# A change to a kernel

A Trainium2 kernel in Tile. Each change is traced through the code before it is run; then its result is given, and at the end why.

## The inputs

From the reference program:

~~~python
kernel_name = 'mk_seq_preln_d2_jaxref_r4_5d5b9b'
~~~

The reference program's inputs, by name, type and shape:

~~~text
L0_attn_x: float32 [8, 1024, 256]
L0_attn_Wq: float32 [256, 256]
L0_attn_bq: float32 [256]
L0_attn_Wk: float32 [256, 256]
L0_attn_bk: float32 [256]
L0_attn_Wv: float32 [256, 256]
L0_attn_bv: float32 [256]
L0_attn_Wp: float32 [256, 256]
L0_attn_bp: float32 [256]
L0_ffn_gate_w: float32 [8, 256]
L0_ffn_w_up: float32 [8, 768, 256]
L0_ffn_w_down: float32 [8, 256, 384]
L0_ffn_sg_gate: float32 [384, 256]
L0_ffn_sg_up: float32 [384, 256]
L0_ffn_sg_down: float32 [256, 384]
L1_attn_Wq: float32 [256, 256]
L1_attn_bq: float32 [256]
L1_attn_Wk: float32 [256, 256]
L1_attn_bk: float32 [256]
L1_attn_Wv: float32 [256, 256]
L1_attn_bv: float32 [256]
L1_ffn_weight: float32 [256, 256]
L1_ffn_alpha: float32 [1]
L1_ffn_bias: float32 [256]
~~~

## The kernel

This version passes the check below.

~~~python
from contextlib import ExitStack
import concourse.bass as bass
import concourse.tile as tile
from concourse import mybir
from concourse.masks import make_identity
from concourse._compat import with_exitstack
F32 = mybir.dt.float32
U32 = mybir.dt.uint32
AF = mybir.ActivationFunctionType
ALU = mybir.AluOpType
AX = mybir.AxisListType
PSUM = bass.MemoryType.PSUM
B, S, D = 8, 1024, 256
H, HD = 16, 16
NT = S // 128
NE = 8
HALF = 384
NF = HALF // 128
EPS = 1e-5
BIG = 1e30
BQ0, BK0, BQ1, BK1, ALPHA, NCOL = 0, 4, 6, 10, 12, 13
BV0, BP0, BV1, BT1 = 0, 1, 2, 3
@with_exitstack
def seq_kernel(
    ctx: ExitStack,
    tc: tile.TileContext,
    x_in: bass.AP,
    wq0: bass.AP,
    wk0: bass.AP,
    wv0: bass.AP,
    wp0: bass.AP,
    gate: bass.AP,
    w_up: bass.AP,
    w_down: bass.AP,
    wq1: bass.AP,
    wk1: bass.AP,
    wv1: bass.AP,
    wt1: bass.AP,
    cols: bass.AP,
    rows: bass.AP,
    out: bass.AP,
):
    nc = tc.nc
    const = ctx.enter_context(tc.tile_pool(name="const", bufs=1))
    work = ctx.enter_context(tc.tile_pool(name="work", bufs=1))
    small = ctx.enter_context(tc.tile_pool(name="small", bufs=2))
    ps_s = ctx.enter_context(tc.tile_pool(name="ps_s", bufs=4, space=PSUM))
    ps_t = ctx.enter_context(tc.tile_pool(name="ps_t", bufs=2, space=PSUM))
    ps_o = ctx.enter_context(tc.tile_pool(name="ps_o", bufs=2, space=PSUM))
    def psum_s():
        return ps_s.tile([128, 512], F32, tag="s", name="pss")
    def psum_t():
        return ps_t.tile([128, 512], F32, tag="t", name="pst")
    def psum_o():
        return ps_o.tile([128, 512], F32, tag="o", name="pso")
    def load_x(b):
        x = work.tile([128, NT, D], F32, tag="x", name="x", bufs=2)
        src = x_in[b].rearrange("(t p) d -> p t d", p=128)
        for i in range(4):
            nc.sync.dma_start(x[:, 2 * i : 2 * i + 2, :], src[:, 2 * i : 2 * i + 2, :])
        return x
    def resident(src, name):
        t = const.tile(list(src.shape), F32, name=name)
        nc.sync.dma_start(t, src)
        return t
    x_next = load_x(0)
    wq = [resident(wq0, "wq0_sb")]
    wk = [resident(wk0, "wk0_sb")]
    wv = [resident(wv0, "wv0_sb")]
    cols_sb = resident(cols, "cols_sb")
    rows_sb = const.tile([128, 4, D], F32, name="rows_sb")
    nc.sync.dma_start(rows_sb, rows.partition_broadcast(128))
    wp_sb = resident(wp0, "wp0_sb")
    gate_sb = resident(gate, "gate_sb")
    up_sb, down_sb = [], []
    for e in range(NE + 1):
        up_sb.append(resident(w_up[e], f"up{e}_sb"))
        down_sb.append(resident(w_down[e], f"down{e}_sb"))
    wq.append(resident(wq1, "wq1_sb"))
    wk.append(resident(wk1, "wk1_sb"))
    wv.append(resident(wv1, "wv1_sb"))
    wt_sb = resident(wt1, "wt1_sb")
    ident = const.tile([128, 128], F32, name="ident")
    make_identity(nc, ident)
    ones = const.tile([128, 128], F32, name="ones")
    nc.gpsimd.memset(ones, 1.0)
    neg_half = const.tile([128, NT], F32, name="neg_half")
    nc.gpsimd.memset(neg_half, -0.5)
    iota8 = const.tile([128, NE], F32, name="iota8")
    nc.gpsimd.iota(
        iota8, [[1, NE]], base=0, channel_multiplier=0, allow_small_or_imprecise_dtypes=True
    )
    mask0 = const.tile([128, 384], F32, name="mask0")
    nc.gpsimd.memset(mask0, 0.0)
    nc.gpsimd.affine_select(
        out=mask0[:, 0:128], in_=mask0[:, 0:128], compare_op=ALU.is_ge, fill=-BIG,
        base=0, pattern=[[1, 128]], channel_multiplier=-1,
    )
    nc.gpsimd.affine_select(
        out=mask0[:, 256:384], in_=mask0[:, 256:384], compare_op=ALU.is_ge, fill=-BIG,
        base=0, pattern=[[-1, 128]], channel_multiplier=1,
    )
    mask_mid = const.tile([128, 384], F32, name="mask_mid")
    nc.gpsimd.memset(mask_mid, 0.0)
    nc.gpsimd.memset(mask_mid[64:128, 128:192], -BIG)
    nc.gpsimd.memset(mask_mid[0:64, 320:384], -BIG)
    mask_edge = const.tile([128, 384], F32, name="mask_edge")
    nc.gpsimd.memset(mask_edge, 0.0)
    nc.gpsimd.memset(mask_edge[0:64, 128:256], -BIG)
    nc.gpsimd.memset(mask_edge[64:128, 256:384], -BIG)
    def ternary():
        part = small.tile([128, 1], F32, tag="tern", name="part")
        nc.vector.tensor_reduce(part, wt_sb, AX.XY, ALU.add, apply_absolute_value=True)
        ps = psum_o()
        nc.tensor.matmul(ps[:, 0:1], lhsT=ones, rhs=part, start=True, stop=True)
        mean = small.tile([128, 1], F32, tag="mean", name="mean")
        nc.vector.tensor_scalar(mean, ps[:, 0:1], 1.0 / (D * D), None, ALU.mult)
        delta = small.tile([128, 2], F32, tag="delta", name="delta")
        nc.vector.tensor_scalar(delta[:, 0:1], mean, 0.7, None, ALU.mult)
        nc.vector.tensor_scalar(delta[:, 1:2], mean, -0.7, None, ALU.mult)
        alpha = cols_sb[:, ALPHA : ALPHA + 1]
        for c in range(2):
            neg = small.tile([128, D], F32, tag="ao", name="neg")
            w = wt_sb[:, c, :]
            nc.vector.tensor_scalar(neg, w, delta[:, 1:2], alpha, ALU.is_lt, ALU.mult)
            nc.vector.tensor_scalar(w, w, delta[:, 0:1], alpha, ALU.is_gt, ALU.mult)
            nc.vector.tensor_tensor(w, w, neg, ALU.subtract)
    def norm_transposed(x, key_order):
        stats = small.tile([128, NT, 6], F32, tag="stats", name="stats")
        mv = small.tile([128, NT, 2], F32, tag="mv", name="mv")
        for j in range(NT):
            nc.vector.bn_stats(stats[:, j, :], x[:, j, :])
            nc.vector.bn_aggr(mv[:, j, :], stats[:, j, :])
        var = small.tile([128, NT], F32, tag="var", name="var")
        nc.vector.tensor_scalar(var, mv[:, :, 1], EPS, None, ALU.add)
        rstd = small.tile([128, NT], F32, tag="rstd", name="rstd")
        nc.gpsimd.tensor_tensor(rstd, var, neg_half, ALU.pow)
        xnT = work.tile([128, 2, S], F32, tag="xnT", name="xnT")
        for jp in range(NT // 2):
            ps = psum_t()
            pv = ps.rearrange("p (c j t) -> p c j t", c=2, j=2)
            for jj in range(2):
                j = 2 * jp + jj
                xn = small.tile([128, D], F32, tag="xn", name="xn")
                nc.vector.tensor_scalar(
                    xn, x[:, j, :], mv[:, j, 0:1], rstd[:, j : j + 1], ALU.subtract, ALU.mult
                )
                for c in range(2):
                    nc.tensor.transpose(pv[:, c, jj, :], xn[:, c * 128 : (c + 1) * 128], ident)
            pc = ps.rearrange("p (c t) -> p c t", c=2)
            if not key_order:
                pieces = [(0, 256, jp * 256)]
            elif jp == 0:
                pieces = [(0, 64, 0), (64, 256, 128)]
            elif jp == NT // 2 - 1:
                pieces = [(0, 192, 832), (192, 256, 64)]
            else:
                pieces = [(0, 256, jp * 256 + 64)]
            for lo, hi, to in pieces:
                nc.scalar.copy(xnT[:, :, to : to + hi - lo], pc[:, :, lo:hi])
        return xnT
    def qkv(xnT, layer):
        scale = 1.0 / 16.0 if layer == 0 else 0.25
        bq, bk, bv = ((BQ0, BK0, BV0), (BQ1, BK1, BV1))[layer]
        q = work.tile([128, 2, 2, S], F32, tag="q", name="q")
        k = work.tile([128, 2, S], F32, tag="k", name="k")
        v = work.tile([128, NT, H, HD + 1], F32, tag="v", name="v")
        nc.gpsimd.memset(v[:, :, :, HD : HD + 1], 1.0)
        for c in range(2):
            f = slice(c * 128, (c + 1) * 128)
            for half in range(2):
                t = slice(half * 512, (half + 1) * 512)
                for par in range(2):
                    ps = psum_s()
                    for kc in range(2):
                        nc.tensor.matmul(
                            ps, lhsT=wq[layer][:, kc, par, f], rhs=xnT[:, kc, t],
                            start=(kc == 0), stop=(kc == 1),
                        )
                    if layer == 0:
                        pieces = [(0, 512, half * 512)]
                    elif half == 0:
                        pieces = [(0, 128, 0), (128, 192, 960), (192, 512, 128)]
                    else:
                        pieces = [(0, 512, 448)]
                    i = bq + par * 2 + c
                    for lo, hi, to in pieces:
                        nc.vector.tensor_scalar(
                            q[:, par, c, to : to + hi - lo], ps[:, lo:hi],
                            cols_sb[:, i : i + 1], scale, ALU.add, ALU.mult,
                        )
                ps = psum_s()
                for kc in range(2):
                    nc.tensor.matmul(
                        ps, lhsT=wk[layer][:, kc, f], rhs=xnT[:, kc, t],
                        start=(kc == 0), stop=(kc == 1),
                    )
                nc.scalar.activation(
                    k[:, c, t], ps, AF.Identity, bias=cols_sb[:, bk + c : bk + c + 1], scale=1.0
                )
        bvv = rows_sb[:, bv, :].rearrange("p (h d) -> p h d", h=H)
        for j in range(NT):
            ps = psum_o()
            for kc in range(2):
                nc.tensor.matmul(
                    ps[:, 0:D], lhsT=xnT[:, kc, j * 128 : (j + 1) * 128], rhs=wv[layer][:, kc, :],
                    start=(kc == 0), stop=(kc == 1),
                )
            nc.vector.tensor_tensor(
                v[:, j, :, 0:HD], ps[:, 0:D].rearrange("p (h d) -> p h d", h=H), bvv, ALU.add
            )
        return q, k, v
    copies = [0]
    def spread_copy(dst, src):
        copies[0] += 1
        if copies[0] % 2:
            nc.vector.tensor_copy(dst, src)
        else:
            nc.scalar.copy(dst, src)
    def runs(tiles):
        found = []
        for n, kt in enumerate(tiles):
            if found and found[-1][1] + found[-1][2] == kt * 128:
                found[-1][2] += 128
            else:
                found.append([n * 128, kt * 128, 128])
        return found
    def scores(q, k, qt, tiles, mask, heads):
        nmax = small.tile([128, len(heads), 3], F32, tag="nmax", name="nmax", bufs=3)
        got = []
        for i, h in enumerate(heads):
            c, r, par = h // 8, (h % 8) // 2, h % 2
            rs = slice(32 * r, 32 * r + 32)
            qs = q[rs, par, c, qt * 128 : (qt + 1) * 128]
            parts = [tiles[n : n + 4] for n in range(0, len(tiles), 4)]
            pss, ps_p = [], []
            for part in parts:
                ps = psum_s()
                for at, key, n in runs(part):
                    nc.tensor.matmul(
                        ps[:, at : at + n], lhsT=qs, rhs=k[rs, c, key : key + n],
                        start=True, stop=True,
                    )
                pss.append(ps)
            if mask is not None:
                n = 128 * len(tiles)
                p = work.tile([128, 512], F32, tag="p", name="p", bufs=5)
                nc.vector.tensor_tensor_reduce(
                    out=p[:, 0:n], in0=pss[0][:, 0:n], in1=mask, scale=-1.0, scalar=3e38,
                    op0=ALU.add, op1=ALU.min, accum_out=nmax[:, i, 0:1],
                )
                nc.scalar.activation(
                    p[:, 0:n], p[:, 0:n], AF.Exp, bias=nmax[:, i, 0:1], scale=-1.0
                )
                ps_p.append(p)
            else:
                for m, ps in enumerate(pss):
                    nc.vector.tensor_reduce(
                        nmax[:, i, 1 + m : 2 + m], ps, AX.X, ALU.max, negate=True
                    )
                nc.vector.tensor_tensor(
                    nmax[:, i, 0:1], nmax[:, i, 1:2], nmax[:, i, 2:3], ALU.min
                )
                for ps in pss:
                    p = work.tile([128, 512], F32, tag="p", name="p", bufs=5)
                    nc.scalar.activation(p, ps, AF.Exp, bias=nmax[:, i, 0:1], scale=1.0)
                    ps_p.append(p)
            got.append((h, parts, ps_p))
        return got
    def weighted(po, v, got):
        for h, parts, ps_p in got:
            for m, (part, p) in enumerate(zip(parts, ps_p)):
                n = len(part)
                pt = psum_t()
                for i in range(n):
                    nc.tensor.transpose(
                        pt[:, i * 128 : (i + 1) * 128], p[:, i * 128 : (i + 1) * 128], ident
                    )
                pT = work.tile([128, 512], F32, tag="pT", name="pT", bufs=3)
                spread_copy(pT[:, 0 : n * 128], pt[:, 0 : n * 128])
                for i, kt in enumerate(part):
                    nc.tensor.matmul(
                        po[:, h, :], lhsT=pT[:, i * 128 : (i + 1) * 128], rhs=v[:, kt, h, :],
                        start=(m == 0 and i == 0),
                        stop=(m == len(parts) - 1 and i == n - 1),
                    )
    ORDER = [8 * c + 2 * r + par for c in range(2) for par in range(2) for r in range(4)]
    def attention(q, k, v, plan, finish):
        waiting = None
        outs = {}
        def drain(qt, first, last, got):
            if first:
                outs[qt] = psum_o()
            po = outs[qt][:, 0 : H * (HD + 1)].rearrange("p (h d) -> p h d", h=H)
            weighted(po, v, got)
            if last:
                rsum = small.tile([128, H, 1], F32, tag="rsum", name="rsum")
                nc.vector.reciprocal(rsum, po[:, :, HD : HD + 1])
                ao = small.tile([128, D], F32, tag="ao", name="ao")
                nc.vector.tensor_tensor(
                    ao.rearrange("p (h d) -> p h d", h=H), po[:, :, 0:HD],
                    rsum.to_broadcast([128, H, HD]), ALU.mult,
                )
                del outs[qt]
                finish(qt, ao)
        for qt, tiles, mask in plan:
            size = 4 if mask is not None else 1
            for n in range(0, H, size):
                got = scores(q, k, qt, tiles, mask, ORDER[n : n + size])
                if waiting is not None:
                    drain(*waiting)
                waiting = (qt, n == 0, n + size == H, got)
        drain(*waiting)
    def attention0(x):
        xnT = norm_transposed(x, False)
        bp = rows_sb[:, BP0, :].unsqueeze(1).to_broadcast([128, NT, D])
        nc.gpsimd.tensor_tensor(x, x, bp, ALU.add)
        q, k, v = qkv(xnT, 0)
        def finish(qt, ao):
            pt = psum_t()
            for c in range(2):
                nc.tensor.transpose(
                    pt[:, c * 128 : (c + 1) * 128], ao[:, c * 128 : (c + 1) * 128], ident
                )
            aoT = small.tile([128, D], F32, tag="aoT", name="aoT")
            nc.scalar.copy(aoT, pt[:, 0:D])
            ps = psum_o()
            for c in range(2):
                nc.tensor.matmul(
                    ps[:, 0:D], lhsT=aoT[:, c * 128 : (c + 1) * 128], rhs=wp_sb[:, c, :],
                    start=(c == 0), stop=(c == 1),
                )
            nc.vector.tensor_tensor(x[:, qt, :], ps[:, 0:D], x[:, qt, :], ALU.add)
        plan = []
        for qt in range(NT):
            lo, hi = max(0, qt - 1), min(NT, qt + 2)
            at = (lo - qt + 1) * 128
            plan.append((qt, list(range(lo, hi)), mask0[:, at : at + (hi - lo) * 128]))
        attention(q, k, v, plan, finish)
    def experts0(x):
        xnT = norm_transposed(x, False)
        pl = psum_o()
        for j in range(NT):
            for kc in range(2):
                nc.tensor.matmul(
                    pl[:, j * NE : (j + 1) * NE], lhsT=xnT[:, kc, j * 128 : (j + 1) * 128],
                    rhs=gate_sb[:, kc, :], start=(kc == 0), stop=(kc == 1),
                )
        lg = small.tile([128, NT, NE], F32, tag="lg", name="lg", bufs=1)
        nc.vector.tensor_copy(lg.rearrange("p t e -> p (t e)"), pl[:, 0 : NT * NE])
        top = small.tile([128, NT, 8], F32, tag="top", name="top", bufs=1)
        idx = small.tile([128, NT, 8], U32, tag="idx", name="idx", bufs=1)
        for j in range(NT):
            nc.vector.max(top[:, j, :], lg[:, j, :])
            nc.vector.max_index(idx[:, j, :], top[:, j, :], lg[:, j, :])
        idf = small.tile([128, NT, 2], F32, tag="idf", name="idf", bufs=1)
        nc.vector.tensor_copy(idf, idx[:, :, 0:2])
        w = small.tile([128, NT, 2], F32, tag="w", name="w", bufs=1)
        ex = small.tile([128, NT, 1], F32, tag="ex", name="ex", bufs=1)
        den = small.tile([128, NT, 1], F32, tag="den", name="den", bufs=1)
        nc.vector.tensor_tensor(ex, top[:, :, 1:2], top[:, :, 0:1], ALU.subtract)
        nc.scalar.activation(ex, ex, AF.Exp)
        nc.vector.tensor_scalar(den, ex, 1.0, 2.0, ALU.add, ALU.mult)
        nc.vector.reciprocal(w[:, :, 0:1], den)
        nc.vector.tensor_tensor(w[:, :, 1:2], w[:, :, 0:1], ex, ALU.mult)
        comb = small.tile([128, NT, NE], F32, tag="comb", name="comb", bufs=1)
        sec = small.tile([128, NT, NE], F32, tag="sec", name="sec", bufs=1)
        io = iota8.unsqueeze(1).to_broadcast([128, NT, NE])
        for n, to in ((0, comb), (1, sec)):
            nc.vector.tensor_tensor(
                to, io, idf[:, :, n : n + 1].to_broadcast([128, NT, NE]), ALU.is_equal
            )
            nc.vector.tensor_tensor(
                to, to, w[:, :, n : n + 1].to_broadcast([128, NT, NE]), ALU.mult
            )
        nc.vector.tensor_tensor(comb, comb, sec, ALU.add)
        def up(e, half):
            t = slice(half * 512, (half + 1) * 512)
            hs = []
            for fc in range(NF):
                pair = []
                for part in range(2):
                    ps = psum_s()
                    f0 = part * HALF + fc * 128
                    for kc in range(2):
                        nc.tensor.matmul(
                            ps, lhsT=up_sb[e][:, kc, f0 : f0 + 128], rhs=xnT[:, kc, t],
                            start=(kc == 0), stop=(kc == 1),
                        )
                    pair.append(ps)
                th = work.tile([128, 512], F32, tag="th", name="th", bufs=2)
                nc.scalar.activation(th, pair[0], AF.Tanh, scale=0.5)
                h = work.tile([128, 512], F32, tag="h", name="h", bufs=4)
                nc.vector.scalar_tensor_tensor(h, th, 1.0, pair[0], ALU.add, ALU.mult)
                nc.vector.tensor_tensor(h, h, pair[1], ALU.mult)
                hs.append(h)
            return hs
        def down(e, half, hs):
            for jj in range(4):
                j = half * 4 + jj
                ps = psum_o()
                for fc in range(NF):
                    nc.tensor.matmul(
                        ps[:, 0:D], lhsT=hs[fc][:, jj * 128 : (jj + 1) * 128],
                        rhs=down_sb[e][:, fc, :], start=(fc == 0), stop=(fc == NF - 1),
                    )
                by = 0.5 if e == NE else comb[:, j, e : e + 1]
                nc.vector.scalar_tensor_tensor(
                    x[:, j, :], ps[:, 0:D], by, x[:, j, :], ALU.mult, ALU.add
                )
        for e in range(NE + 1):
            for half in range(2):
                down(e, half, up(e, half))
    def attention1(x):
        xnT = norm_transposed(x, True)
        q, k, v = qkv(xnT, 1)
        def finish(qt, ao):
            if 0 < qt < NT - 1:
                nc.vector.tensor_tensor(x[:, qt, :], x[:, qt, :], ao, ALU.add)
            else:
                low, high = (0, NT - 1) if qt == 0 else (NT - 1, 0)
                for t, ps in ((low, slice(0, 64)), (high, slice(64, 128))):
                    nc.vector.tensor_tensor(x[ps, t, :], x[ps, t, :], ao[ps, :], ALU.add)
        plan = [(0, list(range(NT)), None)]
        for qt in range(1, NT - 1):
            plan.append((qt, [0, qt, qt + 1], mask_mid))
        plan.append((NT - 1, [0, 1, NT - 1], mask_edge))
        attention(q, k, v, plan, finish)
    def ternary1(x, b):
        xnT = norm_transposed(x, False)
        bt = rows_sb[:, BT1, :].unsqueeze(1).to_broadcast([128, NT, D])
        nc.gpsimd.tensor_tensor(x, x, bt, ALU.add)
        dst = out[b].rearrange("(t p) d -> p t d", p=128)
        for j in range(NT):
            ps = psum_o()
            for kc in range(2):
                nc.tensor.matmul(
                    ps[:, 0:D], lhsT=xnT[:, kc, j * 128 : (j + 1) * 128], rhs=wt_sb[:, kc, :],
                    start=(kc == 0), stop=(kc == 1),
                )
            nc.vector.tensor_tensor(x[:, j, :], ps[:, 0:D], x[:, j, :], ALU.add)
            if j % 2:
                nc.sync.dma_start(dst[:, j - 1 : j + 1, :], x[:, j - 1 : j + 1, :])
    for b in range(B):
        x = x_next
        if b + 1 < B:
            x_next = load_x(b + 1)
        attention0(x)
        if b == 0:
            ternary()
        experts0(x)
        attention1(x)
        ternary1(x, b)
def _laid_out(i):
    import numpy as np
    def kxn(w):
        return np.ascontiguousarray(w.T.reshape(w.shape[1] // 128, 128, w.shape[0]).transpose(1, 0, 2))
    odd = (np.arange(D) // HD) % 2 == 1
    def by_parity(w):
        t = kxn(w)
        a = np.zeros((128, 2, 2, D), w.dtype)
        a[:, :, 0, ~odd] = t[:, :, ~odd]
        a[:, :, 1, odd] = t[:, :, odd]
        return a
    up = np.concatenate(
        [i["L0_ffn_w_up"], np.concatenate([i["L0_ffn_sg_gate"], i["L0_ffn_sg_up"]])[None]]
    )
    down = np.concatenate([i["L0_ffn_w_down"], i["L0_ffn_sg_down"][None]])
    cols = np.zeros((NCOL, 128), np.float32)
    for at_q, at_k, bq, bk in (
        (BQ0, BK0, i["L0_attn_bq"], i["L0_attn_bk"]),
        (BQ1, BK1, i["L1_attn_bq"], i["L1_attn_bk"]),
    ):
        for par in range(2):
            row = np.zeros(D, np.float32)
            row[odd == (par == 1)] = bq[odd == (par == 1)]
            cols[at_q + 2 * par : at_q + 2 * par + 2] = row.reshape(2, 128)
        cols[at_k : at_k + 2] = bk.reshape(2, 128)
    cols[ALPHA] = np.broadcast_to(i["L1_ffn_alpha"], (128,))
    return {
        "x": np.ascontiguousarray(i["L0_attn_x"]),
        "wq0": by_parity(i["L0_attn_Wq"]),
        "wk0": kxn(i["L0_attn_Wk"]),
        "wv0": kxn(i["L0_attn_Wv"]),
        "wp0": kxn(i["L0_attn_Wp"]),
        "gate": kxn(i["L0_ffn_gate_w"]),
        "w_up": np.stack([kxn(w) for w in up]),
        "w_down": np.stack([kxn(w) for w in down]),
        "wq1": by_parity(i["L1_attn_Wq"]),
        "wk1": kxn(i["L1_attn_Wk"]),
        "wv1": kxn(i["L1_attn_Wv"]),
        "wt1": kxn(i["L1_ffn_weight"]),
        "cols": np.ascontiguousarray(cols.T),
        "rows": np.stack(
            [i["L0_attn_bv"], i["L0_attn_bp"], i["L1_attn_bv"], i["L1_ffn_bias"]]
        ),
    }
def kernel(**inputs):
    import numpy as _np
    import concourse.bacc as _bacc
    import concourse.tile as _tile
    from concourse import mybir as _mybir
    from concourse.bass_utils import run_bass_kernel_spmd as _run
    laid = _laid_out({n: _np.asarray(a) for n, a in inputs.items()})
    nc = _bacc.Bacc("TRN2", target_bir_lowering=False, num_devices=1)
    arrays, args = {}, []
    for name, a in laid.items():
        arrays[f"in_{name}_dram"] = a
        args.append(
            nc.dram_tensor(
                f"in_{name}_dram", a.shape, _mybir.dt.from_np(a.dtype), kind="ExternalInput"
            ).ap()
        )
    args.append(nc.dram_tensor("out_0_dram", (B, S, D), F32, kind="ExternalOutput").ap())
    with _tile.TileContext(nc) as tc:
        seq_kernel(tc, *args)
    r = _run(nc, [arrays], core_ids=[0])
    return r.results[0]["out_0_dram"]
~~~

## The check

Each version is built for the chip and then run in the instruction-level simulator with its race detector on. The run must end, and the outputs must be finite and agree with the reference within bounds. A version can fail by a data race, a semaphore race, a deadlock, NaN or inf, wrong values, a read of memory that it has not written, or a refusal by the build. The simulator fills memory that was never written with NaN and refuses most reads of bytes that still belong to an earlier tile. Tile gives a tile its slot at its first write; tiles of one tag take their slots in the order in which the code first writes them, while other ready work may be reordered; a deadlock over slots is found when the kernel is built.

## Change 1, to the kernel above

~~~diff
--- before.py
+++ after.py
@@ -18,7 +18,7 @@
 NF = HALF // 128
 EPS = 1e-5
 BIG = 1e30
-BQ0, BK0, BQ1, BK1, ALPHA, NCOL = 0, 4, 6, 10, 12, 13
+BQ0, BK0, BQ1, BK1, ALPHA, SQ, SK, NCOL = 0, 2, 6, 8, 12, 13, 17, 19
 BV0, BP0, BV1, BT1 = 0, 1, 2, 3
 @with_exitstack
 def seq_kernel(
@@ -44,8 +44,9 @@
     const = ctx.enter_context(tc.tile_pool(name="const", bufs=1))
     work = ctx.enter_context(tc.tile_pool(name="work", bufs=1))
     small = ctx.enter_context(tc.tile_pool(name="small", bufs=2))
-    ps_s = ctx.enter_context(tc.tile_pool(name="ps_s", bufs=4, space=PSUM))
-    ps_t = ctx.enter_context(tc.tile_pool(name="ps_t", bufs=2, space=PSUM))
+    stream = ctx.enter_context(tc.tile_pool(name="stream", bufs=3))
+    ps_s = ctx.enter_context(tc.tile_pool(name="ps_s", bufs=3, space=PSUM))
+    ps_t = ctx.enter_context(tc.tile_pool(name="ps_t", bufs=3, space=PSUM))
     ps_o = ctx.enter_context(tc.tile_pool(name="ps_o", bufs=2, space=PSUM))
     def psum_s():
         return ps_s.tile([128, 512], F32, tag="s", name="pss")
@@ -63,6 +64,12 @@
         t = const.tile(list(src.shape), F32, name=name)
         nc.sync.dma_start(t, src)
         return t
+    def expert_weights(e):
+        up = stream.tile(list(w_up[e].shape), F32, tag="up", name="up_sb")
+        nc.sync.dma_start(up, w_up[e])
+        down = stream.tile(list(w_down[e].shape), F32, tag="down", name="down_sb")
+        nc.sync.dma_start(down, w_down[e])
+        return up, down
     x_next = load_x(0)
     wq = [resident(wq0, "wq0_sb")]
     wk = [resident(wk0, "wk0_sb")]
@@ -72,10 +79,6 @@
     nc.sync.dma_start(rows_sb, rows.partition_broadcast(128))
     wp_sb = resident(wp0, "wp0_sb")
     gate_sb = resident(gate, "gate_sb")
-    up_sb, down_sb = [], []
-    for e in range(NE + 1):
-        up_sb.append(resident(w_up[e], f"up{e}_sb"))
-        down_sb.append(resident(w_down[e], f"down{e}_sb"))
     wq.append(resident(wq1, "wq1_sb"))
     wk.append(resident(wk1, "wk1_sb"))
     wv.append(resident(wv1, "wv1_sb"))
@@ -108,6 +111,15 @@
     nc.gpsimd.memset(mask_edge, 0.0)
     nc.gpsimd.memset(mask_edge[0:64, 128:256], -BIG)
     nc.gpsimd.memset(mask_edge[64:128, 256:384], -BIG)
+    maxima = {}
+    for par in range(2):
+        for n in range(2):
+            maxima[par, n] = const.tile([128, 4, 128], F32, name=f"maxima{par}{n}")
+            nc.gpsimd.memset(maxima[par, n], 0.0)
+    max_uses = [0, 0]
+    v = const.tile([128, NT, H, 32], F32, name="v")
+    nc.gpsimd.memset(v, 0.0)
+    nc.gpsimd.memset(v[:, :, :, HD : HD + 1], 1.0)
     def ternary():
         part = small.tile([128, 1], F32, tag="tern", name="part")
         nc.vector.tensor_reduce(part, wt_sb, AX.XY, ALU.add, apply_absolute_value=True)
@@ -160,44 +172,45 @@
                 nc.scalar.copy(xnT[:, :, to : to + hi - lo], pc[:, :, lo:hi])
         return xnT
     def qkv(xnT, layer):
-        scale = 1.0 / 16.0 if layer == 0 else 0.25
         bq, bk, bv = ((BQ0, BK0, BV0), (BQ1, BK1, BV1))[layer]
-        q = work.tile([128, 2, 2, S], F32, tag="q", name="q")
-        k = work.tile([128, 2, S], F32, tag="k", name="k")
-        v = work.tile([128, NT, H, HD + 1], F32, tag="v", name="v")
-        nc.gpsimd.memset(v[:, :, :, HD : HD + 1], 1.0)
+        q = [work.tile([128, 2, S], F32, tag=f"q{par}", name=f"q{par}_") for par in range(2)]
+        k = [work.tile([128, 2, S], F32, tag=f"k{par}", name=f"k{par}_") for par in range(2)]
         for c in range(2):
             f = slice(c * 128, (c + 1) * 128)
             for half in range(2):
                 t = slice(half * 512, (half + 1) * 512)
+                ps = psum_s()
+                for kc in range(2):
+                    nc.tensor.matmul(
+                        ps, lhsT=wq[layer][:, kc, f], rhs=xnT[:, kc, t],
+                        start=(kc == 0), stop=(kc == 1),
+                    )
+                if layer == 0:
+                    pieces = [(0, 512, half * 512)]
+                elif half == 0:
+                    pieces = [(0, 128, 128), (128, 192, 960), (192, 320, 0), (320, 512, 256)]
+                else:
+                    pieces = [(0, 512, 448)]
                 for par in range(2):
-                    ps = psum_s()
-                    for kc in range(2):
-                        nc.tensor.matmul(
-                            ps, lhsT=wq[layer][:, kc, par, f], rhs=xnT[:, kc, t],
-                            start=(kc == 0), stop=(kc == 1),
-                        )
-                    if layer == 0:
-                        pieces = [(0, 512, half * 512)]
-                    elif half == 0:
-                        pieces = [(0, 128, 0), (128, 192, 960), (192, 512, 128)]
-                    else:
-                        pieces = [(0, 512, 448)]
-                    i = bq + par * 2 + c
+                    s = SQ + 2 * layer + par
                     for lo, hi, to in pieces:
                         nc.vector.tensor_scalar(
-                            q[:, par, c, to : to + hi - lo], ps[:, lo:hi],
-                            cols_sb[:, i : i + 1], scale, ALU.add, ALU.mult,
+                            q[par][:, c, to : to + hi - lo], ps[:, lo:hi],
+                            cols_sb[:, bq + c : bq + c + 1], cols_sb[:, s : s + 1],
+                            ALU.add, ALU.mult,
                         )
-                ps = psum_s()
+                ps = psum_t()
                 for kc in range(2):
                     nc.tensor.matmul(
                         ps, lhsT=wk[layer][:, kc, f], rhs=xnT[:, kc, t],
                         start=(kc == 0), stop=(kc == 1),
                     )
-                nc.scalar.activation(
-                    k[:, c, t], ps, AF.Identity, bias=cols_sb[:, bk + c : bk + c + 1], scale=1.0
-                )
+                for par in range(2):
+                    i, s = bk + 2 * par + c, SK + par
+                    nc.scalar.activation(
+                        k[par][:, c, t], ps, AF.Identity,
+                        bias=cols_sb[:, i : i + 1], scale=cols_sb[:, s : s + 1],
+                    )
         bvv = rows_sb[:, bv, :].rearrange("p (h d) -> p h d", h=H)
         for j in range(NT):
             ps = psum_o()
@@ -209,118 +222,166 @@
             nc.vector.tensor_tensor(
                 v[:, j, :, 0:HD], ps[:, 0:D].rearrange("p (h d) -> p h d", h=H), bvv, ALU.add
             )
-        return q, k, v
-    copies = [0]
-    def spread_copy(dst, src):
-        copies[0] += 1
-        if copies[0] % 2:
-            nc.vector.tensor_copy(dst, src)
-        else:
-            nc.scalar.copy(dst, src)
+        return q, k
     def runs(tiles):
         found = []
-        for n, kt in enumerate(tiles):
-            if found and found[-1][1] + found[-1][2] == kt * 128:
-                found[-1][2] += 128
+        for n, t in enumerate(tiles):
+            if found and found[-1][2] == 1:
+                found[-1][2], found[-1][3] = 2, t - found[-1][1]
+            elif found and t == found[-1][1] + found[-1][2] * found[-1][3]:
+                found[-1][2] += 1
             else:
-                found.append([n * 128, kt * 128, 128])
+                found.append([n, t, 1, 1])
         return found
-    def scores(q, k, qt, tiles, mask, heads):
-        nmax = small.tile([128, len(heads), 3], F32, tag="nmax", name="nmax", bufs=3)
-        got = []
-        for i, h in enumerate(heads):
-            c, r, par = h // 8, (h % 8) // 2, h % 2
-            rs = slice(32 * r, 32 * r + 32)
-            qs = q[rs, par, c, qt * 128 : (qt + 1) * 128]
-            parts = [tiles[n : n + 4] for n in range(0, len(tiles), 4)]
-            pss, ps_p = [], []
-            for part in parts:
-                ps = psum_s()
-                for at, key, n in runs(part):
-                    nc.tensor.matmul(
-                        ps[:, at : at + n], lhsT=qs, rhs=k[rs, c, key : key + n],
-                        start=True, stop=True,
+    def columns(a, rows, c, first, n, step):
+        if n == 1 or step == 1:
+            return a[rows, c, first * 128 : (first + n) * 128]
+        return a[rows, c, :].rearrange("p (t s) -> p t s", s=128)[
+            :, first : first + (n - 1) * step + 1 : step, :
+        ]
+    def attention(q, k, keys_of, masks, places, bound, finish):
+        def maximum(c, par, at, place):
+            nm = maxima[par, at]
+            tiles = keys_of[place]
+            for r in range(4):
+                rs = slice(32 * r, 32 * r + 32)
+                qs = q[par][rs, c, place * 128 : (place + 1) * 128]
+                col = 32 * r + (HD if par == 0 else 0)
+                to = nm[:, place % 4, col : col + 1]
+                pss = []
+                for n in range(0, len(tiles), 4):
+                    ps = psum_s()
+                    for at_, first, many, step in runs(tiles[n : n + 4]):
+                        nc.tensor.matmul(
+                            ps[:, at_ * 128 : (at_ + many) * 128], lhsT=qs,
+                            rhs=columns(k[par], rs, c, first, many, step),
+                            start=True, stop=True,
+                        )
+                    pss.append(ps)
+                if masks[place] is not None:
+                    n = 128 * len(tiles)
+                    junk = work.tile([128, 384], F32, tag="junk", name="junk", bufs=2)
+                    nc.vector.tensor_tensor_reduce(
+                        out=junk[:, 0:n], in0=pss[0][:, 0:n], in1=masks[place], scale=-1.0,
+                        scalar=3e38, op0=ALU.add, op1=ALU.min, accum_out=to,
                     )
-                pss.append(ps)
-            if mask is not None:
-                n = 128 * len(tiles)
-                p = work.tile([128, 512], F32, tag="p", name="p", bufs=5)
-                nc.vector.tensor_tensor_reduce(
-                    out=p[:, 0:n], in0=pss[0][:, 0:n], in1=mask, scale=-1.0, scalar=3e38,
-                    op0=ALU.add, op1=ALU.min, accum_out=nmax[:, i, 0:1],
-                )
-                nc.scalar.activation(
-                    p[:, 0:n], p[:, 0:n], AF.Exp, bias=nmax[:, i, 0:1], scale=-1.0
-                )
-                ps_p.append(p)
-            else:
-                for m, ps in enumerate(pss):
-                    nc.vector.tensor_reduce(
-                        nmax[:, i, 1 + m : 2 + m], ps, AX.X, ALU.max, negate=True
-                    )
-                nc.vector.tensor_tensor(
-                    nmax[:, i, 0:1], nmax[:, i, 1:2], nmax[:, i, 2:3], ALU.min
-                )
-                for ps in pss:
-                    p = work.tile([128, 512], F32, tag="p", name="p", bufs=5)
-                    nc.scalar.activation(p, ps, AF.Exp, bias=nmax[:, i, 0:1], scale=1.0)
-                    ps_p.append(p)
-            got.append((h, parts, ps_p))
-        return got
-    def weighted(po, v, got):
-        for h, parts, ps_p in got:
-            for m, (part, p) in enumerate(zip(parts, ps_p)):
-                n = len(part)
-                pt = psum_t()
-                for i in range(n):
-                    nc.tensor.transpose(
-                        pt[:, i * 128 : (i + 1) * 128], p[:, i * 128 : (i + 1) * 128], ident
-                    )
-                pT = work.tile([128, 512], F32, tag="pT", name="pT", bufs=3)
-                spread_copy(pT[:, 0 : n * 128], pt[:, 0 : n * 128])
-                for i, kt in enumerate(part):
-                    nc.tensor.matmul(
-                        po[:, h, :], lhsT=pT[:, i * 128 : (i + 1) * 128], rhs=v[:, kt, h, :],
-                        start=(m == 0 and i == 0),
-                        stop=(m == len(parts) - 1 and i == n - 1),
-                    )
-    ORDER = [8 * c + 2 * r + par for c in range(2) for par in range(2) for r in range(4)]
-    def attention(q, k, v, plan, finish):
-        waiting = None
-        outs = {}
-        def drain(qt, first, last, got):
-            if first:
-                outs[qt] = psum_o()
-            po = outs[qt][:, 0 : H * (HD + 1)].rearrange("p (h d) -> p h d", h=H)
-            weighted(po, v, got)
-            if last:
-                rsum = small.tile([128, H, 1], F32, tag="rsum", name="rsum")
-                nc.vector.reciprocal(rsum, po[:, :, HD : HD + 1])
-                ao = small.tile([128, D], F32, tag="ao", name="ao")
-                nc.vector.tensor_tensor(
-                    ao.rearrange("p (h d) -> p h d", h=H), po[:, :, 0:HD],
-                    rsum.to_broadcast([128, H, HD]), ALU.mult,
-                )
-                del outs[qt]
-                finish(qt, ao)
-        for qt, tiles, mask in plan:
-            size = 4 if mask is not None else 1
-            for n in range(0, H, size):
-                got = scores(q, k, qt, tiles, mask, ORDER[n : n + size])
-                if waiting is not None:
-                    drain(*waiting)
-                waiting = (qt, n == 0, n + size == H, got)
-        drain(*waiting)
+                else:
+                    two = small.tile([128, 2], F32, tag="two", name="two", bufs=3)
+                    for m, ps in enumerate(pss):
+                        nc.vector.tensor_reduce(
+                            two[:, m : m + 1], ps, AX.X, ALU.max, negate=True
+                        )
+                    nc.vector.tensor_tensor(to, two[:, 0:1], two[:, 1:2], ALU.min)
+        def into_q(c, par, at, half):
+            pt = psum_s()
+            for i in range(4):
+                nc.tensor.transpose(pt[:, i * 128 : (i + 1) * 128], maxima[par, at][:, i, :], ident)
+            to = q[par][:, c, half * 512 : (half + 1) * 512]
+            nc.vector.tensor_tensor(to, pt, to, ALU.add)
+        def maxima_of(g):
+            c, par = g // 2, g % 2
+            for half in range(2):
+                at = max_uses[par] % 2
+                max_uses[par] += 1
+                for i in range(4):
+                    maximum(c, par, at, half * 4 + i)
+                    yield
+                into_q(c, par, at, half)
+        def weights(c, par, kt, at):
+            n = 128 * len(at)
+            w = work.tile([128, 4, 512], F32, tag="w", name="w", bufs=3)
+            for r in range(4):
+                rs = slice(32 * r, 32 * r + 32)
+                ps = psum_t()
+                (_, first, many, step), = runs(at)
+                nc.tensor.matmul(
+                    ps[:, 0:n], lhsT=k[par][rs, c, kt * 128 : (kt + 1) * 128],
+                    rhs=columns(q[par], rs, c, first, many, step), start=True, stop=True,
+                )
+                nc.scalar.activation(w[:, r, 0:n], ps[:, 0:n], AF.Exp)
+            bound(w, kt, at)
+            return w
+        def sums(po, c, par, half, kt, at, w, first, last):
+            n = 128 * len(at)
+            (_, place, many, step), = runs(at)
+            place -= 4 * half
+            for r in range(4):
+                rs = slice(32 * r, 32 * r + 32)
+                if many == 1 or step == 1:
+                    to = po[rs, place * 128 : (place + many) * 128]
+                else:
+                    to = po[rs, :].rearrange("p (t s) -> p t s", s=128)[
+                        :, place : place + (many - 1) * step + 1 : step, :
+                    ]
+                nc.tensor.matmul(
+                    to, lhsT=v[:, kt, 8 * c + 2 * r + par, :], rhs=w[:, r, 0:n],
+                    start=first, stop=last, skip_group_check=True,
+                )
+        def attended(g):
+            c, par = g // 2, g % 2
+            waiting = []
+            def step():
+                po, half, kt, at, w, first, last = waiting.pop(0)
+                sums(po, c, par, half, kt, at, w, first, last)
+                if last:
+                    oT = work.tile([128, 512], F32, tag="oT", name="oT", bufs=2)
+                    nc.scalar.copy(oT, po)
+                    pt = psum_o()
+                    for i in range(4):
+                        nc.tensor.transpose(
+                            pt[:, i * 128 : (i + 1) * 128], oT[:, i * 128 : (i + 1) * 128], ident
+                        )
+                    finish(g, half, pt.rearrange("p (t r d) -> p t r d", t=4, r=4))
+            for half in range(2):
+                po = psum_o()
+                todo = places[half]
+                for n, (kt, at) in enumerate(todo):
+                    w = weights(c, par, kt, at)
+                    waiting.append((po, half, kt, at, w, n == 0, n == len(todo) - 1))
+                    if len(waiting) > 1:
+                        step()
+                    yield
+            while waiting:
+                step()
+                yield
+        for _ in maxima_of(0):
+            pass
+        for g in range(4):
+            nxt = maxima_of(g + 1) if g < 3 else iter(())
+            n = sum(map(len, places))
+            done = 0
+            for i, _ in enumerate(attended(g)):
+                while done < 8 * (i + 1) / n:
+                    next(nxt, None)
+                    done += 1
+            for _ in nxt:
+                pass
+    def normalized(pt, to):
+        rsum = small.tile([128, 4, 4, 1], F32, tag="rsum", name="rsum")
+        nc.vector.reciprocal(rsum, pt[:, :, :, HD : HD + 1])
+        nc.vector.tensor_tensor(
+            to, pt[:, :, :, 0:HD], rsum.to_broadcast([128, 4, 4, HD]), ALU.mult
+        )
     def attention0(x):
         xnT = norm_transposed(x, False)
         bp = rows_sb[:, BP0, :].unsqueeze(1).to_broadcast([128, NT, D])
         nc.gpsimd.tensor_tensor(x, x, bp, ALU.add)
-        q, k, v = qkv(xnT, 0)
-        def finish(qt, ao):
-            pt = psum_t()
+        q, k = qkv(xnT, 0)
+        ao = work.tile([128, NT, D], F32, tag="xnT", name="ao")
+        def bound(w, kt, at):
+            for n, qt in enumerate(at):
+                if qt != kt:
+                    sign = 1 if qt < kt else -1
+                    part = w[:, :, n * 128 : (n + 1) * 128]
+                    nc.gpsimd.affine_select(
+                        out=part, in_=part, compare_op=ALU.is_ge, fill=0.0, base=0,
+                        pattern=[[0, 4], [sign, 128]], channel_multiplier=-sign,
+                    )
+        def projected(qt):
+            pt = psum_o()
             for c in range(2):
                 nc.tensor.transpose(
-                    pt[:, c * 128 : (c + 1) * 128], ao[:, c * 128 : (c + 1) * 128], ident
+                    pt[:, c * 128 : (c + 1) * 128], ao[:, qt, c * 128 : (c + 1) * 128], ident
                 )
             aoT = small.tile([128, D], F32, tag="aoT", name="aoT")
             nc.scalar.copy(aoT, pt[:, 0:D])
@@ -331,12 +392,25 @@
                     start=(c == 0), stop=(c == 1),
                 )
             nc.vector.tensor_tensor(x[:, qt, :], ps[:, 0:D], x[:, qt, :], ALU.add)
-        plan = []
+        def finish(g, half, pt):
+            c, par = g // 2, g % 2
+            heads = ao.rearrange("p t (c r e d) -> p t c r e d", c=2, r=4, e=2)
+            normalized(pt, heads[:, half * 4 : half * 4 + 4, c, :, par, :])
+            if g == 3:
+                for i in range(4):
+                    projected(half * 4 + i)
+        keys_of, masks = [], []
         for qt in range(NT):
             lo, hi = max(0, qt - 1), min(NT, qt + 2)
             at = (lo - qt + 1) * 128
-            plan.append((qt, list(range(lo, hi)), mask0[:, at : at + (hi - lo) * 128]))
-        attention(q, k, v, plan, finish)
+            keys_of.append(list(range(lo, hi)))
+            masks.append(mask0[:, at : at + (hi - lo) * 128])
+        places = []
+        for half in range(2):
+            mine = range(half * 4, half * 4 + 4)
+            near = [(kt, [qt for qt in mine if abs(qt - kt) < 2]) for kt in range(NT)]
+            places.append([(kt, at) for kt, at in near if at])
+        attention(q, k, keys_of, masks, places, bound, finish)
     def experts0(x):
         xnT = norm_transposed(x, False)
         pl = psum_o()
@@ -374,17 +448,17 @@
                 to, to, w[:, :, n : n + 1].to_broadcast([128, NT, NE]), ALU.mult
             )
         nc.vector.tensor_tensor(comb, comb, sec, ALU.add)
-        def up(e, half):
+        def up(up_sb, half):
             t = slice(half * 512, (half + 1) * 512)
             hs = []
             for fc in range(NF):
                 pair = []
                 for part in range(2):
-                    ps = psum_s()
+                    ps = (psum_s, psum_t)[part]()
                     f0 = part * HALF + fc * 128
                     for kc in range(2):
                         nc.tensor.matmul(
-                            ps, lhsT=up_sb[e][:, kc, f0 : f0 + 128], rhs=xnT[:, kc, t],
+                            ps, lhsT=up_sb[:, kc, f0 : f0 + 128], rhs=xnT[:, kc, t],
                             start=(kc == 0), stop=(kc == 1),
                         )
                     pair.append(ps)
@@ -395,37 +469,77 @@
                 nc.vector.tensor_tensor(h, h, pair[1], ALU.mult)
                 hs.append(h)
             return hs
-        def down(e, half, hs):
+        def down(e, down_sb, half, hs):
             for jj in range(4):
                 j = half * 4 + jj
                 ps = psum_o()
                 for fc in range(NF):
                     nc.tensor.matmul(
                         ps[:, 0:D], lhsT=hs[fc][:, jj * 128 : (jj + 1) * 128],
-                        rhs=down_sb[e][:, fc, :], start=(fc == 0), stop=(fc == NF - 1),
+                        rhs=down_sb[:, fc, :], start=(fc == 0), stop=(fc == NF - 1),
                     )
                 by = 0.5 if e == NE else comb[:, j, e : e + 1]
                 nc.vector.scalar_tensor_tensor(
                     x[:, j, :], ps[:, 0:D], by, x[:, j, :], ALU.mult, ALU.add
                 )
         for e in range(NE + 1):
+            up_sb, down_sb = expert_weights(e)
             for half in range(2):
-                down(e, half, up(e, half))
+                down(e, down_sb, half, up(up_sb, half))
     def attention1(x):
         xnT = norm_transposed(x, True)
-        q, k, v = qkv(xnT, 1)
-        def finish(qt, ao):
-            if 0 < qt < NT - 1:
-                nc.vector.tensor_tensor(x[:, qt, :], x[:, qt, :], ao, ALU.add)
+        q, k = qkv(xnT, 1)
+        tile_at = [1, 0, 2, 3, 4, 5, 6, 7]
+        def bound(w, kt, at):
+            for n, place in enumerate(at):
+                qt, lo = tile_at[place], n * 128
+                if kt == 0 or qt == 0:
+                    continue
+                if qt == NT - 1:
+                    lo += 0 if kt == 1 else 64
+                    part = w[:, :, lo : lo + 64]
+                elif qt == kt:
+                    part = w[0:64, :, lo + 64 : lo + 128]
+                else:
+                    part = w[64:128, :, lo : lo + 64]
+                nc.gpsimd.memset(part, 0.0)
+        def finish(g, half, pt):
+            c, par = g // 2, g % 2
+            ao = small.tile([128, 4, 4, HD], F32, tag="ao4", name="ao4")
+            normalized(pt, ao)
+            heads = x.rearrange("p t (c r e d) -> p t c r e d", c=2, r=4, e=2)[:, :, c, :, par, :]
+            def add(ps, t, place):
+                n = t.stop - t.start
+                to = heads[ps, t]
+                nc.gpsimd.tensor_tensor(to, to, ao[ps, place : place + n], ALU.add)
+            every = slice(0, 128)
+            low, high = slice(0, 64), slice(64, 128)
+            if half == 0:
+                add(every, slice(1, 2), 0)
+                add(low, slice(0, 1), 1)
+                add(high, slice(7, 8), 1)
+                add(every, slice(2, 4), 2)
             else:
-                low, high = (0, NT - 1) if qt == 0 else (NT - 1, 0)
-                for t, ps in ((low, slice(0, 64)), (high, slice(64, 128))):
-                    nc.vector.tensor_tensor(x[ps, t, :], x[ps, t, :], ao[ps, :], ALU.add)
-        plan = [(0, list(range(NT)), None)]
-        for qt in range(1, NT - 1):
-            plan.append((qt, [0, qt, qt + 1], mask_mid))
-        plan.append((NT - 1, [0, 1, NT - 1], mask_edge))
-        attention(q, k, v, plan, finish)
+                add(every, slice(4, 7), 0)
+                add(low, slice(7, 8), 3)
+                add(high, slice(0, 1), 3)
+        keys_of, masks = [], []
+        for qt in tile_at:
+            if qt == 0:
+                keys_of.append(list(range(NT)))
+                masks.append(None)
+            elif qt < NT - 1:
+                keys_of.append([0, qt, qt + 1])
+                masks.append(mask_mid)
+            else:
+                keys_of.append([0, 1, NT - 1])
+                masks.append(mask_edge)
+        places = []
+        for half in range(2):
+            mine = range(half * 4, half * 4 + 4)
+            met = [(kt, [p for p in mine if kt in keys_of[p]]) for kt in range(NT)]
+            places.append([(kt, at) for kt, at in met if at])
+        attention(q, k, keys_of, masks, places, bound, finish)
     def ternary1(x, b):
         xnT = norm_transposed(x, False)
         bt = rows_sb[:, BT1, :].unsqueeze(1).to_broadcast([128, NT, D])
@@ -456,37 +570,37 @@
     def kxn(w):
         return np.ascontiguousarray(w.T.reshape(w.shape[1] // 128, 128, w.shape[0]).transpose(1, 0, 2))
     odd = (np.arange(D) // HD) % 2 == 1
-    def by_parity(w):
-        t = kxn(w)
-        a = np.zeros((128, 2, 2, D), w.dtype)
-        a[:, :, 0, ~odd] = t[:, :, ~odd]
-        a[:, :, 1, odd] = t[:, :, odd]
-        return a
     up = np.concatenate(
         [i["L0_ffn_w_up"], np.concatenate([i["L0_ffn_sg_gate"], i["L0_ffn_sg_up"]])[None]]
     )
     down = np.concatenate([i["L0_ffn_w_down"], i["L0_ffn_sg_down"][None]])
     cols = np.zeros((NCOL, 128), np.float32)
+    own = [~odd[:128], odd[:128]]
+    first = np.arange(128) % HD == 0
     for at_q, at_k, bq, bk in (
         (BQ0, BK0, i["L0_attn_bq"], i["L0_attn_bk"]),
         (BQ1, BK1, i["L1_attn_bq"], i["L1_attn_bk"]),
     ):
+        cols[at_q : at_q + 2] = bq.reshape(2, 128)
         for par in range(2):
-            row = np.zeros(D, np.float32)
-            row[odd == (par == 1)] = bq[odd == (par == 1)]
-            cols[at_q + 2 * par : at_q + 2 * par + 2] = row.reshape(2, 128)
-        cols[at_k : at_k + 2] = bk.reshape(2, 128)
+            for c in range(2):
+                row = np.where(own[par], bk.reshape(2, 128)[c], 0.0)
+                cols[at_k + 2 * par + c] = np.where(first & ~own[par], 1.0, row)
+    for par in range(2):
+        cols[SQ + par] = np.where(own[par], 1.0 / 16.0, 0.0)
+        cols[SQ + 2 + par] = np.where(own[par], 0.25, 0.0)
+        cols[SK + par] = np.where(own[par], 1.0, 0.0)
     cols[ALPHA] = np.broadcast_to(i["L1_ffn_alpha"], (128,))
     return {
         "x": np.ascontiguousarray(i["L0_attn_x"]),
-        "wq0": by_parity(i["L0_attn_Wq"]),
+        "wq0": kxn(i["L0_attn_Wq"]),
         "wk0": kxn(i["L0_attn_Wk"]),
         "wv0": kxn(i["L0_attn_Wv"]),
         "wp0": kxn(i["L0_attn_Wp"]),
         "gate": kxn(i["L0_ffn_gate_w"]),
         "w_up": np.stack([kxn(w) for w in up]),
         "w_down": np.stack([kxn(w) for w in down]),
-        "wq1": by_parity(i["L1_attn_Wq"]),
+        "wq1": kxn(i["L1_attn_Wq"]),
         "wk1": kxn(i["L1_attn_Wk"]),
         "wv1": kxn(i["L1_attn_Wv"]),
         "wt1": kxn(i["L1_ffn_weight"]),
~~~

### Trace

1. Hunks in order:
- Constants: the `cols` indices are renumbered, with `SQ`, `SK` and NCOL=19.
- Pools: PSUM becomes 3+3+2, and a `stream` pool (bufs=3, tags up and down) replaces the resident expert weights.
- Const tiles: four `maxima` tiles and a persistent `v` [128,8,16,32] appear.
- `qkv`: per-parity `q0`/`q1` and `k0`/`k1`, masked by per-partition scales; new query order in layer 1.
- `runs` and `columns`: strided tile runs.
- `attention`: rewritten with transposed scores, the maximum folded into q, and sums by quadrant into one bank `po`.
- `attention0` and `attention1`: new `bound`, `finish` and `places`; `ao` shares tag xnT.
- `experts0`: weights are streamed, and the pair is taken from ps_s and ps_t.
- `_laid_out`: plain `wq`, new `cols`.

2. Columns: BQ0 is 0-1, BK0 2-5, BQ1 6-7, BK1 8-11, ALPHA 12, SQ 13-16, SK 17-18, which is 19 in all. The host writes `at_k + 2 * par + c` and the kernel reads `bk + 2 * par + c`. `s = SQ + 2 * layer + par` meets `cols[SQ + par]` for layer 0 and `cols[SQ + 2 + par]` for layer 1. Every index agrees.

3. Does zero scaling give the same scores? The q rows of the other parity become (raw+b)*0 = 0. The k rows there become 0*raw+bias, with bias 1.0 only where `first & ~own[par]`. For par 0 that is row 32r+16, for par 1 row 32r. `col = 32 * r + (HD if par == 0 else 0)` names the same row. While `maximum` runs, q is 0 in that row, so the 1 adds nothing. `into_q` then adds the transposed `maxima`, zero except in those columns, because the memset came first and columns are fixed per parity. Each (par, c, half) is altered once per layer, after its four maxima. The exponent becomes s − max, as wanted. A [128,1] scale and bias are legal operands of the activation by the Trainium skill's ScalarE page.

4. Sign of the maximum: with scale −1.0 and min, the accumulator holds min(−(s+mask)) = −max. The unmasked place uses negated maxima joined by min. Both agree with an addition into q.

5. Layer 1 query order: key order puts tokens 0-63 and 960-1023 in columns 0-127, then tokens 64.. from column 128. The new pieces send 0-128 to place 1, 128-192 to 960, 192-320 (tokens 128-255) to place 0, 320-512 to 256, and the second half to 448. That covers 0-1023 once: 0-127, 128-255, 256-447, 448-959, 960-1023. `tile_at = [1, 0, 2, ...]` agrees.

6. Does `(_, first, many, step), = runs(at)` always get exactly one run? Layer 1 half 0, keys by place: [0,1,2], all, [0,2,3], [0,3,4]. So kt 0: [0,1,2,3]; 1: [0,1]; 2: [0,1,2]; 3: [1,2,3]; 4: [1,3]; 5, 6, 7: [1]. [1,3] is one run of step 2, sliced 1:4:2. Half 1: kt 0: [4..7]; 1: [7]; 4: [4]; 5: [4,5]; 6: [5,6]; 7: [6,7]. Layer 0 windows are contiguous. One run in each case. In `maximum`, [0,6,7] gives tiles 0 and 6 by 0:7:6, then 7 at column block 2.

7. Accumulation in `po`: the first trip has `start=first` on each r, that is on each 32-partition quadrant. The PSUM page of the Trainium skill says such a matmul clears the bits of the whole bank in its quadrant, and a later one without the flag overwrites where the bit is clear. Layer 0 half 1: kt 3 starts block 4 only; kt 4 adds to block 4 and overwrites block 5; kt 5 adds to 4 and 5 and overwrites 6; kt 7 ends on 6 and 7. No second start reaches that quadrant, so sums survive. All four blocks are written before `nc.scalar.copy(oT, po)`. The four r share K=128 and differ in column tile, a permitted pairing; the K=32 row tiles each write their own `ps`.

8. Masks after the exponential. Layer 0, qt>kt: the old mask kept key ≥ query. The new sign −1 gives key partition − query ≥ 0; qt<kt is the mirror. Layer 1, kt=qt: keys 0-63 with queries 64-127 are zeroed; kt=qt+1: keys 64-127 with queries 0-63; the edge tile zeroes queries 0-63 at kt 1 and 64-127 at kt 7. These are the transposes of `mask_mid` and `mask_edge`. An unmasked exponential can exceed 1, but overflow would need a score gap near 88; the weights are not printed, and normed inputs with scale 1/16 or 0.25 make it unlikely.

9. Output mapping: `po` row 32r+d is head 8c+2r+par, element d. After the transposes, `p (t r d)` has d=32, and the ones column HD is the denominator, at least about 1. `finish` of layer 1: place 0 goes to tile 1, place 1 to tile 0 low and 7 high, 2-3 to 2-3, 4-6 to 4-6, place 7 to tile 7 low and 0 high. This matches step 5. In layer 0, `projected` runs at g == 3, when all four groups of that half are in `ao`.

10. Slots. Could ps_o (2) lock? `po` of half 1 is named before half 0's last `step()`, but its first write comes after it. So the order is po0, pt0, projections, po1; po0 frees after `oT`, pt0 after `normalized`. A place with 8 key tiles holds 2 of 3 ps_s slots. `w` holds at most 2 of 3 before a `sums`. `ao` enters the xnT slot after `qkv` has read xnT, and experts0's xnT enters after the projections. No cycle appears.

11. Generators: layer 0 n=10, so i=0 takes 1 maximum, i=4 reaches 4, i=9 reaches 8; `for _ in nxt: pass` runs the last `into_q`. Layer 1 n=14 ends the same way. Group g+1 is therefore ready before `attended(g+1)`.

12. Space: q and k 32 KiB, w 24, x 16, v 16, maxima 8, xnT 8, stream 27; with the rest well below the 208 KiB usable. PSUM is 8 banks.

13. Legality: no GpSimd operand lies in PSUM; `into_q` and `normalized` take one PSUM input. Matmuls pair a 2-D side with a 3-D side of equal count (256 columns); the Trainium skill does not say that ranks must match. Column-tile outputs start at 0/32/64/96, as its TensorE page asks.

14. No fault was found. The riskiest access is the partial accumulation in `po`, closed by `start=first` issued once per quadrant, and remaining doubt lies in the builder's view of mixed-rank matmul operands. A pass is expected.

Verdict before the run: it passes the check (chance of passing: 80 in 100).

### Result

The version passed the check. It also gave the right result on a Trainium2 chip.

## Why change 1 passed

A near version read memory that it had not written, or went out of bounds:

~~~text
RuntimeError: Attempt to read data for psum tensor pso_426 (id: 55) accessed memory that's potentially conflicting with
  - pso_277 (line 56, id: 19)
~~~

From that version to this one (the hunks that bear on the fault; 6 others are left out):

~~~diff
--- before.py
+++ after.py
@@ -118,4 +118,7 @@
             nc.gpsimd.memset(maxima[par, n], 0.0)
     max_uses = [0, 0]
+    v = const.tile([128, NT, H, 32], F32, name="v")
+    nc.gpsimd.memset(v, 0.0)
+    nc.gpsimd.memset(v[:, :, :, HD : HD + 1], 1.0)
     def ternary():
         part = small.tile([128, 1], F32, tag="tern", name="part")
@@ -173,6 +176,4 @@
         q = [work.tile([128, 2, S], F32, tag=f"q{par}", name=f"q{par}_") for par in range(2)]
         k = [work.tile([128, 2, S], F32, tag=f"k{par}", name=f"k{par}_") for par in range(2)]
-        v = work.tile([128, NT, H, HD + 1], F32, tag="v", name="v")
-        nc.gpsimd.memset(v[:, :, :, HD : HD + 1], 1.0)
         for c in range(2):
             f = slice(c * 128, (c + 1) * 128)
@@ -306,5 +307,5 @@
             place -= 4 * half
             for r in range(4):
-                rs = slice(32 * r, 32 * r + HD + 1)
+                rs = slice(32 * r, 32 * r + 32)
                 if many == 1 or step == 1:
                     to = po[rs, place * 128 : (place + many) * 128]
~~~

The fragile place is `nc.scalar.copy(oT, po)`, which reads all 128 partitions and 512 columns of a tile whose bank had an earlier owner. The four column blocks are filled over the `kt` loop. Each quadrant is filled only because `rs = slice(32 * r, 32 * r + 32)` is matched by 32 columns of `v[:, kt, 8 * c + 2 * r + par, :]`. `nc.gpsimd.memset(v, 0.0)` defines columns 17 to 31, the second memset sets column `HD` to 1.0, and `qkv` later writes only `0:HD`. The padding rows are therefore written, as zeros.

In the near version `v` had `HD + 1` = 17 columns and `rs` ended at `32 * r + HD + 1`. Rows 17 to 31 of each quadrant, 60 of 128 partitions, were never written in `po`, yet the copy read them. The message names `pso_426` against `pso_277`, two tiles from the same `psum_o` pool. The reader is likely this copy: no instruction is named, but it is the read that covers unwritten rows.

The deciding rule comes from the stated check and the message: most reads of bytes that still belong to an earlier tile are refused, this one among them. The stale rows become columns 17 to 31 after the transposes, and `normalized` reads only columns 0 to 16, so harm on a chip is unlikely (not run).

The trace in hindsight. The forecast was right. Steps 7 and 9 carried it, but only in part. Step 7 closed the columns ("All four blocks are written") and step 9 gave `d=32`; no step stated that padding rows 17 to 31 are written, or cited `nc.gpsimd.memset(v, 0.0)`.

Step 11 is false in "`for _ in nxt: pass` runs the last `into_q`" and, for layer 1, "ends the same way". `attended` yields 11 and 15 times; on the last trip 8.8 and 8.57 exceed `done` = 8, so the ninth `next(nxt, None)` runs it.

Step 8's view of overflow rested on unprinted weights, and step 13 left mixed-rank operands open; the pass settles both for these inputs and this build.

To carry over. When matmuls fill a PSUM tile by 32-partition quadrants and a later copy reads the whole tile, check that the stationary operand has all 32 columns, padding included and initialised, besides checking that every column block is written.
